# A change to a kernel

A Trainium2 kernel in raw Bass. Each change is traced through the code before it is run; then its result is given, and at the end why.

## The inputs

From the reference program:

~~~python
kernel_name = 'mk_decoder_postln_d1_seqx_r4_22a567'
~~~

The reference program's inputs, by name, type and shape:

~~~text
x: float32 [4, 512, 512]
itok_BxS_13_99985: int32 [4, 512]
ctx_2048: float32 [4, 512, 512]
L0_attn_w_attn: float32 [512, 1536]
L0_attn_b_attn: float32 [1536]
L0_attn_w_proj: float32 [512, 512]
L0_attn_b_proj: float32 [512]
L0_ffn_Wr: float32 [512, 8]
L0_ffn_Wg: float32 [8, 512, 352]
L0_ffn_Wu: float32 [8, 512, 352]
L0_ffn_Wd: float32 [8, 352, 512]
L0_ffn_Sg: float32 [512, 1408]
L0_ffn_Su: float32 [512, 1408]
L0_ffn_Sd: float32 [1408, 512]
L0_ffn_Wsg: float32 [512, 1]
~~~

## The kernel

This version passes the check below. Parts that the changes do not touch are left out, as marked.

~~~python
from contextlib import ExitStack
import numpy as np
import concourse.bass as bass
from concourse import mybir
F32 = mybir.dt.float32
F32R = mybir.dt.float32r
F16 = mybir.dt.float16
BF16 = mybir.dt.bfloat16
I32 = mybir.dt.int32
U32 = mybir.dt.uint32
ALU = mybir.AluOpType
ACT = mybir.ActivationFunctionType
AX = mybir.AxisListType.X
P = 128
# ... lines 15 to 17 left out
def attention_steps(B, QT, NG):
    def product(kind, *at):
        return [(kind, *at, part) for part in range(3)]
    def spread(slots, extra):
        out, taken = [], 0
        for n, s in enumerate(slots):
            out += s
            upto = len(extra) * (n + 1) // len(slots)
            out += extra[taken:upto]
            taken = upto
        return out
    steps = []
# ... lines 30 to 42 stand in the diff
        if s % 4 == 0 and b:
            for i in range(QT):
                fill += product("V", b, i)
        if s % 4 == 1:
            turn = [("XT", b + 1, i) for i in range(QT)] if b + 1 < B else []
            out = [product("PR", b - 1, i) for i in range(QT)] if b else [[]] * QT
            fill += turn[:2] + out[0] + out[1] + out[2] + turn[2:] + out[3]
# ... lines 50 to 58 stand in the diff
        if s + 2 < NG:
            steps += product("Q", s + 2) + p1[:2] + product("K", s + 2) + p1[2:4]
# ... lines 61 to 79 stand in the diff
            if m == 8 and p1:
                one += [("M", s + 1)]
            slots += [one]
# ... lines 83 to 96 stand in the diff
def attention_phase(nc, sems, acc, store, ident, powm, pos, table, x, w_attn, b_attn, w_proj, b_proj, tokens, ctx_w, sorted_x1, sorted_x2):
    B, T, C = x.shape
    H, D = 16, 32
    KC = C // P
    QT = T // P
    G = H // 4
    NG = B * G
    SCALE = float(D) ** -0.5
    AUX = 3 * D
    UNITS = 10
    STACK = 16 * 24
    E = ctx_w.shape[0]
    NT = B * QT
    NS = table.shape[2]
    steps = attention_steps(B, QT, NG)
    SHARED = ("XT", "Q", "K", "V", "PR", "M", "CW", "CNT")
    PARTS = ("Q", "K", "V", "PR")
    bank_of, use_of, uses = {}, {}, [0, 0]
    for s in steps:
        if s[0] in SHARED and (s[0] not in PARTS or s[-1] == 0):
            key = s[:-1] if s[0] in PARTS else s
            n = sum(uses) % 2
            bank_of[key], use_of[key] = n, uses[n]
            uses[n] += 1
    hi_order = {}
# ... lines 122 to 146 left out
    with ExitStack() as ctx:
        def sb(name, shape, dt):
            return ctx.enter_context(nc.sbuf_tensor(f"attn_{name}", shape, dt))
        def sem(name):
            return sems.enter_context(nc.semaphore(f"attn_{name}"))
        WN, XN = KC * 3 * C, KC * T
        w_hi = store[:, 0:WN].rearrange("p (k n) -> p k n", k=KC)
        w_lo = store[:, WN:2 * WN].rearrange("p (k n) -> p k n", k=KC)
# ... lines 155 to 159 left out
        x_in = sb("x_in", [P, 2, C], F32)
        ch_hi = sb("ch_hi", [P, 2, T], F32R)
        ch_lo = sb("ch_lo", [P, 2, T], F32R)
        qS = [sb(f"qS{s}", [P, 4, T], F32R) for s in range(3)]
        kS = [sb(f"kS{s}", [P, 4, T], F32R) for s in range(3)]
        p_f, v_f, y_f, flip = acc[:, 0:UNITS, :], acc[:, UNITS:UNITS + QT, :], acc[:, 14, :], acc[:, 15, :]
        yT_hi = sb("yT_hi", [P, G, T], F32R)
        yT_lo = sb("yT_lo", [P, G, T], F32R)
# ... lines 168 to 176 left out
        rsum = sb("rsum", [P, T // D], F32)
# ... lines 178 to 185 left out
        few = [y_f[:, 64 * n:64 * n + 64] for n in range(8)]
# ... lines 187 to 193 left out
        above = flip[:, 0:(E + 1) * NT].rearrange("p (e t) -> p e t", t=NT)
        pre = flip[:, 128:128 + (NT + 1) * E].rearrange("p (t e) -> p t e", e=E)
        counted = flip[:, 384:384 + 2 * NT * E]
        past = flip[0:1, 256:256 + NS * (E - 1)].rearrange("p (s e) -> p s e", e=E - 1)
        psS = ctx.enter_context(nc.psum_tensor("psS", [P, 2, 512], F32))
        psE = ctx.enter_context(nc.psum_tensor("psE", [P, 2, 512], F32))
# ... lines 200 to 207 stand in the diff
        onehot_done = sem("onehot_done")
        clear1_done = sem("clear1_done")
        clear2_done = sem("clear2_done")
        tid_in = sem("tid_in")
# ... lines 212 to 218 stand in the diff
        bias_in = sem("bias_in")
        x_ready = [sem("x_ready0"), sem("x_ready1")]
        z_in = sem("z_in")
        x0_in = [x_ready[0], x_ready[1], wp_in, wp_in]
        zb_done = sem("zb_done")
        sh_full = [sem("sh_full0"), sem("sh_full1")]
        sh_free = [sem("sh_free0"), sem("sh_free1")]
        hi_done = sem("hi_done")
        stack_in = sem("stack_in")
        s_full = sem("s_full")
# ... lines 229 to 232 left out
        pv_done = sem("pv_done")
        flip_done = sem("flip_done")
        norm_done = sem("norm_done")
        yh_done = sem("yh_done")
        yl_done = sem("yl_done")
# ... lines 238 to 242 left out
        x1_done = sem("x1_done")
        x1_out = sem("x1_out")
        block = ctx.enter_context(nc.Block())
# ... lines 246 to 260 stand in the diff
                      for rows, done in ((sorted_x1, clear1_done), (sorted_x2, clear2_done))
                      for n in range(0, rows.shape[0] // P, 3)]
            n_clear2 = sum(done is clear2_done for _, done, _, _ in pieces)
            def clear():
                rows, done, lo, hi = pieces.pop(0)
                sp.dma_start(rows[lo * P:hi * P, :].rearrange("(n p) c -> p n c", p=P),
                             zero[:].unsqueeze(1).broadcast_to([P, hi - lo, C])).then_inc(done, 16)
            def load_cw(n):
                was = ("XT", B - 1, n + 2) if n < 2 else ("CW", n - 2)
                sp.wait_ge(sh_full[bank_of[was]], use_of[was] + 1)
                sp.dma_start(x_in[:, n % 2, :], ctx_w[n // KC, (n % KC) * P:(n % KC + 1) * P, :]).then_inc(x_ready[n % 2], 16)
            sp.wait_ge(zero_ready, 4)
            for s in steps:
                if s[0] in ("Q", "K") and s[-1] == 2:
                    qk, g = "QK".index(s[0]), s[1]
                    sp.wait_ge(sh_free[bank_of[s[:2]]], use_of[s[:2]] + 1)
                    if g >= 3 and qk == 0:
# ... lines 278 to 283 stand in the diff
                                         part[i * D:(i + 1) * D, qk, :].bitcast(F32)).then_inc(stack_in, 16)
                    if qk == 1 and g % 4 == 2 and g // 4 + 1 < B:
                        load_x(g // 4 + 1, 0)
                        load_x(g // 4 + 1, 1)
                    if (qk, g) == (1, NG - 1):
                        load_cw(0)
# ... lines 290 to 297 stand in the diff
                clear()
            sp.wait_ge(clear2_done, 16 * n_clear2)
            sp.wait_ge(x1_out, 16 * QT * B)
        @block.gpsimd
        def _(pool):
            pool.memset(ident[:], 0.0).then_inc(zero_ready, 1)
            pool.wait_ge(zero_ready, 1)
            pool.affine_select(out=ident[:], in_=ident[:], compare_op=ALU.not_equal, fill=1.0, base=0,
# ... lines 306 to 312 left out
            pool.affine_select(out=mask[:, 3 * P:T], in_=mask[:, 3 * P:T], compare_op=ALU.is_ge, fill=BELOW_ALL, base=0,
                               pattern=[[-1, P]], channel_multiplier=1).then_inc(consts_ready, 1)
            pool.affine_select(out=onehot[:], in_=onehot[:], compare_op=ALU.not_equal, fill=1.0, base=-AUX,
# ... lines 316 to 326 left out
            for s in steps:
                kind = s[0]
                if kind == "P2":
# ... lines 330 to 332 left out
                    blocks = p_f[:, u, :].rearrange("p (a n) -> p a n", n=P)
                    at = blocks[:, 0:1, :] if u < 4 else blocks[:, 0:4:3, :] if u < 8 else blocks[:, 0:4:2, :]
                    pool.affine_select(out=at, in_=at, compare_op=ALU.is_ge, fill=drop, base=0,
                                       pattern=[[0, at.shape[1]], [1, P]], channel_multiplier=-1).then_inc(mask_done, 1)
                elif kind == "YH":
                    g = s[1]
                    pool.wait_ge(yh_done, g + 1)
                    pool.tensor_tensor(yT_lo[:, g % 4, :], y_f, yT_hi[:, g % 4, :].bitcast(F32), ALU.subtract).then_inc(yl_done, 1)
                elif kind == "ZB":
                    b = s[1]
                    if b == 0:
                        pool.wait_ge(bias_in, 48)
                        for i in range(QT):
                            pool.wait_ge(x0_in[i], 16)
                            pool.wait_ge(sh_full[bank_of["XT", 0, i]], use_of["XT", 0, i] + 1)
                    else:
                        pool.wait_ge(z_in, 16 * b)
                    pool.tensor_tensor(z[:], z[:], bp[:].unsqueeze(1).broadcast_to([P, QT, C]), ALU.add).then_inc(zb_done, 1)
# ... lines 351 to 370 left out
        def _(pe):
            pe.wait_ge(ident_done, 1)
            def take(s):
                if first(s):
                    k = key_of(s)
                    if use_of[k]:
                        pe.wait_ge(sh_free[bank_of[k]], use_of[k])
                return psT[:, bank_of[key_of(s)], :]
            def give(s, instruction):
                if closing(s):
                    instruction.then_inc(sh_full[bank_of[key_of(s)]], 1)
            def product(s, lhs, rhs):
                out = take(s)
                a, c = ((0, 0), (1, 0), (0, 1))[s[-1]]
                for k in range(KC):
                    last = pe.matmul(out, lhs[a](k), rhs[c](k), start=(s[-1] == 0 and k == 0), stop=(s[-1] == 2 and k == KC - 1))
                give(s, last)
            for s in steps:
                kind = s[0]
                if kind == "XT":
                    b, i = s[1:]
                    out = take(s)
                    if b:
                        pe.wait_ge(x_ready[i % 2], 16 * (2 * (b - 1) + i // 2 + 2))
                    else:
                        pe.wait_ge(x0_in[i], 16)
                    rows = x_in[:, i % 2, :] if b else z[:, i, :]
# ... lines 398 to 400 left out
                elif kind == "CW":
                    n = s[1]
                    out = take(s)
                    pe.wait_ge(x_ready[n % 2], 16 * (2 * (B - 1) + 2 + n // 2))
                    for c in range(KC):
                        last = pe.transpose(out[:, c * P:(c + 1) * P], x_in[:, n % 2, c * P:(c + 1) * P], ident[:])
                    give(s, last)
                elif kind == "CNT":
# ... lines 409 to 411 left out
                    chosen = sel_b[:].rearrange("p t e -> p (t e)")
                    pe.matmul(out[:, 0:NT * E], below[:], chosen, start=True, stop=True)
                    give(s, pe.matmul(out[:, NT * E:2 * NT * E], all_ones[:], chosen, start=True, stop=True))
# ... lines 415 to 422 stand in the diff
                    product(s, [lambda k: w_hi[:, k, c0:c0 + P], lambda k: w_lo[:, k, c0:c0 + P]],
# ... lines 424 to 438 stand in the diff
                    g, u = s[1:]
                    n = g * UNITS + u
                    if u == 0:
                        pe.wait_ge(stack_in, STACK * (g + 1))
                    if n >= 2:
                        pe.wait_ge(max_done, n - 1)
                    q, k = qS[g % 3], kS[g % 3]
# ... lines 446 to 449 left out
                elif kind == "M":
# ... lines 451 to 456 left out
                elif kind == "P2":
                    g, u = s[1:]
                    n = g * UNITS + u
                    if u == 0:
                        pe.wait_ge(sh_free[bank_of["M", g]], use_of["M", g] + 1)
# ... lines 462 to 470 left out
                elif kind == "PV":
                    g, j = s[1:]
                    if j == 0:
# ... lines 474 to 476 left out
                        if g:
                            pe.wait_ge(norm_done, g)
                        if g % 4 == 0:
                            for i in range(QT):
                                pe.wait_ge(sh_free[bank_of["V", g // 4, i]], use_of["V", g // 4, i] + 1)
                    for to, values in ((psO, lambda i: v_f[:, j, (g % 4) * P + i * D:(g % 4) * P + (i + 1) * D]), (psN, lambda i: ones[:])):
                        for i in range(4):
                            u, c0 = E_AT[j, i]
                            last = pe.matmul(to[i * D:(i + 1) * D, j * P:T], values(i), p_f[:, u, c0:c0 + (QT - j) * P],
                                             start=(j == 0), stop=(j == QT - 1), tile_position=(0, i * D))
                    if j == QT - 1:
                        last.then_inc(pv_done, 1)
        @block.scalar
        def _(act):
            act.dma_start(bqk[:], b_attn[0:2 * C].rearrange("(c p) -> p c", p=P),
                          allow_slow_non_contiguous=True).then_inc(bias_in, 16)
            act.dma_start(tid[:], tokens.rearrange("(t p) -> p t", p=P), allow_slow_non_contiguous=True).then_inc(tid_in, 16)
            act.dma_start(bv[:], b_attn[2 * C:3 * C].partition_broadcast(P)).then_inc(bias_in, 16)
# ... lines 495 to 509 stand in the diff
                    act.copy(cw_hi[:, e, :, k * P:(k + 1) * P],
                             psT[:, bank_of[s], :].rearrange("p (c n) -> p c n", c=KC)).then_inc(hi_done, 1)
                elif kind in ("Q", "K") and s[-1] == 2:
                    g = s[1]
                    qk = "QK".index(kind)
                    act.wait_ge(sh_full[bank_of[s[:2]]], use_of[s[:2]] + 1)
                    if qk == 0 and g:
# ... lines 517 to 522 stand in the diff
                elif kind == "M":
                    act.wait_ge(sh_full[bank_of[s]], use_of[s] + 1)
                    act.mul(qS[s[1] % 3][AUX:AUX + 4, :, :], psT[0:4, bank_of[s], :].unsqueeze(1).broadcast_to([4, 4, T]),
                            -1.0).then_inc(sh_free[bank_of[s]], 1)
                elif kind == "P2":
                    g, u = s[1:]
                    n = g * UNITS + u
# ... lines 530 to 536 stand in the diff
                elif kind == "YH":
                    g = s[1]
                    act.wait_ge(norm_done, g + 1)
                    if g % 4 == 0 and g:
# ... lines 541 to 546 stand in the diff
            def then(ins):
                stage[0] += 1
                ins.then_inc(route, 1)
                dve.wait_ge(route, stage[0])
            def full(ap, shape, at):
# ... lines 552 to 561 stand in the diff
                    dst = (slice(None), slice(None), slice(i * P, (i + 1) * P))
                    dve.wait_ge(hi_done, hi_order[s] + 1)
                    dve.tensor_tensor(xT_lo[dst], psT[:, bank_of[s], :].rearrange("p (k t) -> p k t", k=KC),
                                      xT_hi[dst].bitcast(F32), ALU.subtract).then_inc(sh_free[bank_of[s]], 1)
                elif kind == "CW":
                    e, k = s[1] // KC, s[1] % KC
                    dst = (slice(None), e, slice(None), slice(k * P, (k + 1) * P))
                    dve.wait_ge(hi_done, hi_order[s] + 1)
                    dve.tensor_tensor(cw_lo[dst], psT[:, bank_of[s], :].rearrange("p (c n) -> p c n", c=KC),
                                      cw_hi[dst].bitcast(F32), ALU.subtract).then_inc(sh_free[bank_of[s]], 1)
                elif kind == "RT1":
# ... lines 573 to 577 left out
                    then(last)
                    then(dve.tensor_tensor(sel.rearrange("p t e -> p e t"), above[:, 0:E, :], above[:, 1:E + 1, :], ALU.subtract))
                    dve.tensor_copy(sel_b[:], sel).then_inc(sel_done, 1)
# ... lines 581 to 594 stand in the diff
                    then(dve.memset(ends[:, 0:1], 0.0))
# ... lines 596 to 601 stand in the diff
                    then(dve.tensor_tensor(picked, posf, sel, ALU.mult))
                    then(dve.tensor_reduce(picked1, picked, AX, ALU.add))
                    dve.tensor_copy(pos[:], picked1).then_inc(pos_done, 1)
# ... lines 605 to 608 left out
                elif kind in ("Q", "K") and s[-1] == 2:
                    g = s[1]
                    qk = "QK".index(kind)
                    if s == ("Q", 0, 2):
                        dve.wait_ge(bias_in, 48)
                    dve.wait_ge(hi_done, hi_order[s[:2]] + 1)
# ... lines 615 to 621 stand in the diff
                    dve.tensor_tensor(v_f[:, s[2], :], psT[:, bank_of[s[:3]], :], bv[:], ALU.add).then_inc(sh_free[bank_of[s[:3]]], 1)
                    if s[1] == 0 and s[2] < 3:
                        dve.tensor_copy(kS[s[2]][AUX:AUX + 4, :, :],
                                        onehot[AUX:AUX + 4, :].unsqueeze(2).broadcast_to([4, 4, T])).then_inc(onehot_done, 1)
                elif kind == "P1":
# ... lines 627 to 629 left out
                    for t, i, c0 in s_segments(u):
                        scores = psS[:, n % 2, c0:c0 + (t + 1) * P]
                        last = dve.tensor_tensor_reduce(scores, scores, mask[:, (3 - t) * P:T], 1.0, BELOW_ALL, ALU.add, ALU.max,
# ... lines 633 to 649 stand in the diff
                    if i == 0:
                        dve.wait_ge(zb_done, b + 1)
                    dve.tensor_tensor(z[:, i, :], psT[:, bank_of[s[:3]], :], z[:, i, :], ALU.add).then_inc(sh_free[bank_of[s[:3]]], 1)
                    dve.wait_ge(sh_free[bank_of[s[:3]]], use_of[s[:3]] + 1)
                    dve.bn_stats(stats[:, i, :], z[:, i, :]).then_inc(stats_done, 1)
                elif kind == "LN1":
# ... lines 656 to 660 left out
                elif kind == "LN2":
                    b, i = s[1:]
                    dve.wait_ge(rstd_done, b * QT + i + 1)
                    dve.tensor_scalar(z[:, i, :], z[:, i, :], mv[:, i, 0:1], rstd[:, i:i + 1],
                                      ALU.subtract, ALU.mult).then_inc(x1_done, 1)
def chosen_weights(store, E, KC, C):
    half = E * KC * C
    return (store[:, 0:half].rearrange("p (e k n) -> p e k n", e=E, k=KC),
            store[:, half:2 * half].rearrange("p (e k n) -> p e k n", e=E, k=KC))
# ... lines 670 to 676 left out
def chosen_phase(nc, sems, store, ident, powm, pos, table, acc, x2_in, sorted_x, sorted_y, E):
    NT, C = acc.shape[1:]
    KC = C // P
    NS = table.shape[2]
    with ExitStack() as ctx:
        def sb(name, shape, dt):
            return ctx.enter_context(nc.sbuf_tensor(f"chosen_{name}", shape, dt))
        def sem(name):
            return sems.enter_context(nc.semaphore(f"chosen_{name}"))
        w_hi, w_lo = chosen_weights(store, E, KC, C)
# ... lines 687 to 722 left out
        def _(sp):
            def load_x(s):
                sp.dma_start(xs[:, s % 4, :], sorted_x[s * P:(s + 1) * P, :]).then_inc(xs_in[s % 4], 16)
# ... lines 726 to 744 left out
        def _(pe):
# ... lines 746 to 776 left out
            for s in range(NS):
# ... lines 778 to 782 left out
                was = w
# ... lines 784 to 788 left out
        def _(act):
            def high_x(s):
# ... lines 791 to 793 left out
                act.copy(xT_hi[s % 2][:], psX[:, s % 2, :].rearrange("p (k n) -> p k n", k=KC)).then_inc(x_high, 1)
            high_x(0)
            for s in range(NS):
# ... lines 797 to 805 left out
                act.copy(hT_hi[s % 2][:], psH[:, s % 2, :].rearrange("p (k n) -> p k n", k=KC)).then_inc(h_high, 1)
        @block.vector
        def _(dve):
            def low_x(s):
                dve.wait_ge(x_high, s + 1)
                dve.tensor_tensor(xT_lo[s % 2][:], psX[:, s % 2, :].rearrange("p (k n) -> p k n", k=KC),
                                  xT_hi[s % 2][:].bitcast(F32), ALU.subtract).then_inc(x_low, 1)
# ... lines 813 to 826 left out
            def normalise(s):
                dve.wait_ge(rstd_done, s + 1)
                dve.tensor_scalar(z[:, s % 4, :], z[:, s % 4, :], mv[:, s % 2, 0:1], rstd[:, s % 2:s % 2 + 1],
                                  ALU.subtract, ALU.mult).then_inc(x2_done, 1)
            low_x(0)
            for s in range(NS):
# ... lines 833 to 835 left out
                dve.tensor_tensor(h_f[:, s % 2, :], psG[:, s % 2, :], silu[:, s % 2, :], ALU.mult).then_inc(h_done, 1)
# ... lines 837 to 841 left out
                dve.tensor_tensor(hT_lo[s % 2][:], psH[:, s % 2, :].rearrange("p (k n) -> p k n", k=KC),
                                  hT_hi[s % 2][:].bitcast(F32), ALU.subtract).then_inc(h_low, 1)
# ... lines 844 to 847 left out
def routed_phase(nc, sems, ident, powm, acc, x2_in, out_dram, sorted_x, sorted_y, router, experts, shared):
    NT, C = acc.shape[1:]
    KC = C // P
    E, F, TOP = experts[0].shape[0], experts[0].shape[2], 2
# ... lines 852 to 857 left out
    QN = 512
    NQ = NT * P // QN
    QT = QN // P
    HALF = NQ // 2
    steps = [(q, c) for q in range(NQ) for c in range(CH)]
    PART = HALF * CH
    WG, WD = KC * F, FC * C
    WU = 2 * KC * P
    with ExitStack() as ctx:
        def sb(name, shape, dt):
            return ctx.enter_context(nc.sbuf_tensor(f"routed_{name}", shape, dt))
        def sem(name):
            return sems.enter_context(nc.semaphore(f"routed_{name}"))
# ... lines 871 to 909 left out
        ex, pr, rank, picked, posf, within, total = (wgu[:, 2, 256 + 128 * n:256 + 128 * (n + 1)].rearrange("p (t e) -> p t e", t=NT)
                                                     for n in range(7))
        counted = wgu[:, 2, 256 + 128 * 5:256 + 128 * 7]
        pre = wgu[:, 2, 1216:1216 + (NT + 1) * E].rearrange("p (t e) -> p t e", e=E)
        more = wgu[:, 2, 1408:1408 + E * NT].rearrange("p (e t) -> p e t", e=E)
        before = wgu[:, 2, 1536:1536 + E * E].rearrange("p (e f) -> p e f", e=E)
# ... lines 916 to 970 left out
        x_ready = sem("x_ready")
# ... lines 972 to 996 left out
        def _(sp):
# ... lines 998 to 1008 left out
            def load_x(s):
                sp.dma_start(xs[:, s % 3, :], sorted_x[s * P:(s + 1) * P, :]).then_inc(xs_in[s % 3], 16)
# ... lines 1011 to 1118 left out
        def _(pe):
# ... lines 1120 to 1127 left out
            def moving(q):
                at = (q % HALF) * QN
# ... lines 1130 to 1144 left out
            def shared_up(n):
# ... lines 1146 to 1149 left out
                for m, out in ((0, s_gate[slot]), (1, s_up[slot])):
                    if n == COUNT_AT and m == 1:
                        pe.wait_ge(count_read, 1)
                    at = m * KC * P
# ... lines 1154 to 1176 left out
            def turn_x(s):
                pe.wait_ge(xs_in[s % 3], 16 * (s // 3 + 1))
                if s >= 2:
                    pe.wait_ge(x_ready, s - 1)
# ... lines 1181 to 1183 left out
            def up(s):
                b = entry(pe, t_slot3, s, 2)
                pe.wait_ge(x_ready, s + 1)
                if s >= 2:
                    pe.wait_ge(h_done, s - 1)
                for m, out in ((0, t_gate[s % 2]), (1, t_up[s % 2])):
                    if s < 2 and m == 1:
                        pe.wait_ge(s_read, (HALF - 1) * QT + s + 1)
                    for k in range(KC):
                        at = m * WG + k * F
# ... lines 1194 to 1246 left out
        def _(act):
            def split_up(n):
# ... lines 1249 to 1252 left out
                act.copy(s_hi[:, slot, 0:WU], sraw[:, slot, 0:WU]).then_inc(su_high, 1)
            def split_down(n):
# ... lines 1255 to 1257 left out
                act.copy(s_hi[:, slot, WU:WU + C], sraw[:, slot, WU:WU + C]).then_inc(sd_high, 1)
            def shared_step(n):
# ... lines 1260 to 1269 left out
                act.copy(h_hi[:, slot, :], h_f[:, slot, :]).then_inc(s_h_high, 1)
                if n + 1 < len(steps):
                    split_down(n + 1)
            def turn_x(s):
# ... lines 1274 to 1276 left out
                act.copy(xT_f[:, s % 2], t_x[s % 2].rearrange("p (k n) -> p k n", k=KC)).then_inc(x_ready, 1)
            def split_w(s):
                changed, version, b = entry(act, t_changed, s, 1), entry(act, t_version, s, E - 1), entry(act, t_slot2, s, 1)
                with act.If(changed > 0):
                    act.wait_ge(wdraw_in, ONE + version * 32 + 32)
                    act.copy(wd_hi[:, bass.ds(b, 1), :].rearrange("p a n -> p (a n)"), wdraw[:]).then_inc(wd_high, 1)
            def copy_y(s):
# ... lines 1284 to 1286 left out
                act.copy(y_sb[:, s % 2, :], t_y).then_inc(y_copied, 1)
            for t in range(NT):
                act.wait_ge(turn_full, t + 1)
                at = (t % (HALF * QT)) * P
                act.copy(xT_hi[t // (HALF * QT)][:, :, at:at + P], turned[t % 2].rearrange("p (k n) -> p k n", k=KC)).then_inc(turn_high, 1)
                if t == 0:
                    act.wait_ge(small_in, 32)
                    act.copy(wr_hi[:], wr_raw[:]).then_inc(wr_done, 1)
# ... lines 1295 to 1303 left out
            for s in range(NS):
# ... lines 1305 to 1313 left out
                act.copy(hT_hi[:, s % 2], t_hT[:, 0:FC * P].rearrange("p (k n) -> p k n", k=FC)).then_inc(h_high, 1)
# ... lines 1315 to 1320 left out
        def _(dve):
# ... lines 1322 to 1328 left out
            def route_softmax():
                whole = [P, NT, E]
                then(dve.tensor_reduce(row, lg[:, :, 0:E], AX, ALU.max))
                dve.tensor_tensor(ex, lg[:, :, 0:E], bcast(row, whole, 2), ALU.subtract).then_inc(shifted, 1)
# ... lines 1333 to 1340 left out
            def route_rank(hf):
                HT = NT // 2
                quad = [P, HT, E, E]
                half = pr[:, hf * HT:(hf + 1) * HT, :]
# ... lines 1345 to 1356 left out
            def route_count():
                dve.wait_ge(count_full, 1)
                dve.tensor_copy(counted, s_up[0][:, 0:2 * NT * E]).then_inc(count_read, 1)
# ... lines 1360 to 1397 left out
            def split_up(n):
                slot = n % 2
                dve.wait_ge(su_high, n + 1)
                dve.tensor_tensor(s_lo[:, slot, 0:WU], sraw[:, slot, 0:WU], s_hi[:, slot, 0:WU].bitcast(F32), ALU.subtract).then_inc(su_low, 1)
            def split_down(n):
                slot = n % 2
                dve.wait_ge(sd_high, n + 1)
                dve.tensor_tensor(s_lo[:, slot, WU:WU + C], sraw[:, slot, WU:WU + C], s_hi[:, slot, WU:WU + C].bitcast(F32),
                                  ALU.subtract).then_inc(sd_low, 1)
            def shared_step(n):
# ... lines 1408 to 1411 left out
                dve.tensor_tensor(h_f[:, slot, :], s_up[slot], h_f[:, slot, :], ALU.mult).then_inc(s_h, 1)
                dve.wait_ge(s_h_high, n + 1)
                dve.tensor_tensor(h_lo[:, slot, :], h_f[:, slot, :], h_hi[:, slot, :].bitcast(F32), ALU.subtract).then_inc(s_h_low, 1)
# ... lines 1415 to 1450 left out
            for t in range(NT):
                dve.wait_ge(turn_high, t + 1)
                at = (t % (HALF * QT)) * P
                dst = (slice(None), slice(None), slice(at, at + P))
                half = t // (HALF * QT)
# ... lines 1456 to 1520 left out
def decoder_kernel(nc, x, itok, ctx_w, w_attn, b_attn, w_proj, b_proj, wr, wg, wu, wd, sg, su, sd, wsg, out):
    B, T, C = x.shape
    NT, E, KC = B * T // P, ctx_w.shape[0], C // P
# ... lines 1524 to 1528 left out
    with ExitStack() as keep, ExitStack() as sems:
# ... lines 1530 to 1534 left out
        acc = keep.enter_context(nc.sbuf_tensor("acc", [P, NT, C], F32))
        with ExitStack() as weights:
            store = weights.enter_context(nc.sbuf_tensor("store", [P, 2 * E * KC * C], F32R))
# ... lines 1538 to 1561 left out
~~~

## The check

Each version is built for the chip and then run in the instruction-level simulator with its race detector on. The run must end, and the outputs must be finite and agree with the reference within bounds. A version can fail by a data race, a semaphore race, a deadlock, NaN or inf, wrong values, a read of memory that it has not written, or a refusal by the build. The simulator fills memory that was never written with NaN and refuses most reads of bytes that still belong to an earlier tile. The race detector takes semaphore waits and drains, with what follows from them, as order. Queue order serves between TensorE's matmuls and transposes, except in the row-tile case below; on another engine it does not order a compute instruction's write after an earlier compute instruction's read, whatever the distance. It also counts as data races, when nothing orders them, two engines on one PSUM bank and 32-partition quadrant, reads included; two matmuls from different row tiles of one tiling mode into one bank and quadrant; and two Pool instructions in which different Q7 cores both read or both write the same 16 partitions, the cores being counted from each operand's start partition. A wait on an engine's compute instruction covers its earlier compute instructions. Most reads of SBUF or PSUM bytes last written under another tensor's name are refused, padding included.

## Change 1, to the kernel above

~~~diff
--- before.py
+++ after.py
@@ -30,13 +30,9 @@
     for i in range(QT):
         steps += [("XT", 0, i)]
     steps += product("Q", 0) + product("K", 0) + [("RT1",)]
-    for i in range(QT):
-        steps += product("V", 0, i)
-        if i == 0:
-            steps += [("CNT",)]
-    steps += [("RT2",)]
-    steps += spread([[("P1", 0, u)] for u in range(10)], product("Q", 1) + product("K", 1))
-    steps += [("ZB", 0), ("M", 0)]
+    steps += product("V", 0, 0) + [("CNT",), ("RT2", 0)] + product("V", 0, 1) + [("RT2", 1)] + product("V", 0, 2) + [("RT2", 2)]
+    steps += spread([[("P1", 0, u)] for u in range(10)], product("Q", 1) + product("K", 1) + product("V", 0, 3))
+    steps += [("M", 0)]
     for s in range(NG):
         b = s // 4
         fill = []
@@ -50,9 +46,9 @@
             if b:
                 fill += [("LN1", b - 1, i) for i in range(QT)]
         if s == NG - 2:
-            fill += [("CW", n) for n in range(5)]
+            fill += [("CW", n) for n in range(7)]
         if s == NG - 1:
-            fill += [("CW", n) for n in range(5, 10)]
+            fill += [("CW", n) for n in range(7, 14)]
         pv = [("PV", s - 1, j) for j in range(QT)] if s else []
         p1 = [("P1", s + 1, u) for u in range(10)] if s + 1 < NG else []
         p2 = [("P2", s, u) for u in range(10)]
@@ -61,19 +57,19 @@
         else:
             steps += p1[:4]
         steps += pv
-        if s:
-            steps += [("NORM", s - 1)]
         late = s % 4 == 1 and b > 0
         slots = []
         for m in range(10):
             one = [p2[m]]
             if 4 + m < len(p1):
                 one += [p1[4 + m]]
-            if m == 1 and s and not late:
+            if m < 3 and s:
+                one += [("NORM", s - 1, m)]
+            if m == 3 and s and not late:
                 one += [("YH", s - 1)]
-            if m == 2 and s % 4 == 2 and b:
+            if m == 4 and s % 4 == 2 and b:
                 one += [("LN2", b - 1, i) for i in range(QT)]
-            if m == 4 and s % 4 == 2 and b:
+            if m == 6 and s % 4 == 2 and b:
                 one += [("ST", b - 1, i) for i in range(QT)]
             if m == 1 and s % 4 == 3 and b:
                 one += [("LZ", b)]
@@ -83,14 +79,13 @@
         steps += spread(slots, fill)
         if late:
             steps += [("YH", s - 1)]
-        if s % 4 == 3 and b:
+        if s % 4 == 3:
             steps += [("ZB", b)]
-    steps += [("PV", NG - 1, j) for j in range(QT)] + [("NORM", NG - 1)]
-    steps += [("CW", n) for n in range(10, 13)] + [("YH", NG - 1)] + [("CW", n) for n in range(13, 16)]
     b = B - 1
+    steps += [("PV", NG - 1, j) for j in range(QT)] + [("CW", 14), ("NH", 0), ("CW", 15), ("NH", 1)]
     steps += product("PR", b, 0) + product("PR", b, 1) + [("LN1", b, 0)]
-    steps += product("PR", b, 2) + [("LN1", b, 1), ("LN2", b, 0), ("ST", b, 0)]
-    steps += product("PR", b, 3) + [("LN1", b, 2), ("LN2", b, 1), ("ST", b, 1), ("LN1", b, 3)]
+    steps += product("PR", b, 2) + [("LN2", b, 0), ("LN1", b, 1), ("ST", b, 0)]
+    steps += product("PR", b, 3) + [("LN1", b, 2), ("LN2", b, 1), ("LN1", b, 3), ("ST", b, 1)]
     for i in (2, 3):
         steps += [("LN2", b, i), ("ST", b, i)]
     return steps
@@ -200,8 +195,7 @@
         psO = ctx.enter_context(nc.psum_tensor("psO", [P, 512], F32))
         psN = ctx.enter_context(nc.psum_tensor("psN", [P, 512], F32))
         psT = ctx.enter_context(nc.psum_tensor("psT", [P, 2, 512], F32))
-        raw = [p_f[:, 3 * k:3 * k + 3, :].rearrange("p a n -> p (a n)") for k in range(3)]
-        raw += [v_f[:, 0:3, :].rearrange("p a n -> p (a n)")]
+        raw = [p_f[:, 0:4, :], p_f[:, 4:8, :], v_f]
         ident_done = sem("ident_done")
         zero_ready = sem("zero_ready")
         consts_ready = sem("consts_ready")
@@ -212,7 +206,7 @@
         route = sem("route")
         sel_done = sem("sel_done")
         pos_done = sem("pos_done")
-        w_in = [sem(f"w_in{k}") for k in range(KC)]
+        w_in = [sem(f"w_in{n}") for n in range(4)]
         wp_in = sem("wp_in")
         w_hi_done = sem("w_hi_done")
         w_lo_done = sem("w_lo_done")
@@ -246,15 +240,17 @@
         @block.sync
         def _(sp):
             def load_x(b, i):
-                if (b, i) >= (1, 2):
-                    was = ("XT", b, i - 2) if i >= 2 else ("XT", b - 1, i + 2)
+                if b > 1:
+                    was = ("XT", b - 1, i + 2)
                     sp.wait_ge(sh_full[bank_of[was]], use_of[was] + 1)
                 sp.dma_start(x_in[:, i % 2, :], x[b, i * P:(i + 1) * P, :]).then_inc(x_ready[i % 2], 16)
+            for n in range(2):
+                sp.dma_start(raw[0][:, 2 * n:2 * n + 2, :], w_attn[2 * n * P:(2 * n + 2) * P, 0:C].rearrange("(k p) n -> p k n", p=P)).then_inc(w_in[n], 16)
             for i in range(2):
                 sp.dma_start(z[:, i, :], x[0, i * P:(i + 1) * P, :]).then_inc(x0_in[i], 16)
             sp.dma_start(z[:, 2:4, :], x[0, 2 * P:4 * P, :].rearrange("(t p) c -> p t c", p=P)).then_inc(x0_in[2], 16)
-            for k in range(KC):
-                sp.dma_start(raw[k], w_attn[k * P:(k + 1) * P, :]).then_inc(w_in[k], 16)
+            for n in (1, 2):
+                sp.dma_start(raw[n], w_attn[:, n * C:(n + 1) * C].rearrange("(k p) n -> p k n", p=P)).then_inc(w_in[n + 1], 16)
             sp.wait_ge(w_lo_done, 2)
             sp.dma_start(p_f[:, 0:4, :], w_proj.rearrange("(k p) n -> p k n", p=P)).then_inc(wp_in, 16)
             pieces = [(rows, done, n, min(n + 3, rows.shape[0] // P))
@@ -278,6 +274,8 @@
                         sp.wait_ge(e_full, UNITS * (g - 2))
                     dst = (qS, kS)[qk][g % 3]
                     parts = (ch_hi, ch_hi, ch_lo) if qk == 0 else (ch_hi, ch_lo, ch_hi)
+                    if qk == 1 and g < 2:
+                        continue
                     for r, part in enumerate(parts):
                         for i in range(4):
                             sp.dma_start(dst[r * D:(r + 1) * D, i, :].bitcast(F32),
@@ -290,8 +288,6 @@
                         load_cw(1)
                     if g >= 2 and pieces:
                         clear()
-                if s[0] == "XT" and s[1] and s[2] < 2:
-                    load_x(s[1], s[2] + 2)
                 if s[0] == "CW" and s[1] + 2 < E * KC:
                     load_cw(s[1] + 2)
             while pieces:
@@ -415,8 +411,8 @@
                 elif kind in ("Q", "K"):
                     g = s[1]
                     c0 = "QK".index(kind) * C + (g % 4) * P
-                    if s == ("Q", 0, 0):
-                        pe.wait_ge(w_lo_done, KC)
+                    if s in (("Q", 0, 0), ("K", 0, 0)):
+                        pe.wait_ge(w_lo_done, 2 + "QK".index(kind))
                     if kind == "Q" and g % 4 == 0 and s[-1] == 0:
                         for i in range(QT):
                             pe.wait_ge(sh_free[bank_of["XT", g // 4, i]], use_of["XT", g // 4, i] + 1)
@@ -424,15 +420,19 @@
                             [lambda k: xT_hi[:, k, :], lambda k: xT_lo[:, k, :]])
                 elif kind == "V":
                     t0 = s[2] * P
+                    if s == ("V", 0, 0, 0):
+                        pe.wait_ge(w_lo_done, 4)
                     product(s, [lambda k: xT_hi[:, k, t0:t0 + P], lambda k: xT_lo[:, k, t0:t0 + P]],
                             [lambda k: w_hi[:, k, 2 * C:3 * C], lambda k: w_lo[:, k, 2 * C:3 * C]])
                 elif kind == "PR":
                     b, i = s[1:3]
                     t0 = i * P
+                    if (b, i, s[-1]) == (B - 1, QT // 2, 0):
+                        pe.wait_ge(yl_done, 4 * B + 1)
                     if i == 0 and s[-1] == 0:
                         pe.wait_ge(yl_done, 4 * (b + 1))
                         if b == 0:
-                            pe.wait_ge(w_lo_done, KC + 1)
+                            pe.wait_ge(w_lo_done, 5)
                     product(s, [lambda k: yT_hi[:, k, t0:t0 + P], lambda k: yT_lo[:, k, t0:t0 + P]],
                             [lambda k: wp_hi[:, k, :], lambda k: wp_lo[:, k, :]])
                 elif kind == "P1":
@@ -495,15 +495,21 @@
             act.dma_start(bp[:], b_proj.partition_broadcast(P)).then_inc(bias_in, 16)
             for s in steps:
                 kind = s[0]
+                if s == ("XT", 0, 0):
+                    for n in range(2):
+                        act.wait_ge(w_in[n], 16)
+                        act.copy(w_hi[:, 2 * n:2 * n + 2, 0:C], raw[0][:, 2 * n:2 * n + 2, :]).then_inc(w_hi_done, 1)
                 if s == ("Q", 0, 0):
-                    for k in range(KC):
-                        act.wait_ge(w_in[k], 16)
-                        act.copy(w_hi[:, k, :], raw[k]).then_inc(w_hi_done, 1)
+                    for n in (1, 2):
+                        act.wait_ge(w_in[n + 1], 16)
+                        act.copy(w_hi[:, :, n * C:(n + 1) * C], raw[n]).then_inc(w_hi_done, 1)
                     act.wait_ge(bias_in, 48)
                 if kind == "XT":
                     i = s[2]
                     act.wait_ge(sh_full[bank_of[s]], use_of[s] + 1)
                     act.copy(xT_hi[:, :, i * P:(i + 1) * P], psT[:, bank_of[s], :].rearrange("p (k t) -> p k t", k=KC)).then_inc(hi_done, 1)
+                    if s[1] and i < 2:
+                        act.dma_start(x_in[:, i, :], x[s[1], (i + 2) * P:(i + 3) * P, :]).then_inc(x_ready[i], 16)
                 elif kind == "CW":
                     e, k = s[1] // KC, s[1] % KC
                     act.wait_ge(sh_full[bank_of[s]], use_of[s] + 1)
@@ -517,6 +523,16 @@
                         act.wait_ge(stack_in, STACK * g)
                     act.activation(ch_hi[:, qk, :], psT[:, bank_of[s[:2]], :], ACT.Identity,
                                    bias=bqk[:, qk * G + g % 4:qk * G + g % 4 + 1]).then_inc(hi_done, 1)
+                    if qk == 1 and g < 2:
+                        act.wait_ge(hi_done, hi_order[s[:2]] + 1)
+                        for r in (0, 2):
+                            for i in range(4):
+                                act.dma_start(kS[g % 3][r * D:(r + 1) * D, i, :].bitcast(F32),
+                                              ch_hi[i * D:(i + 1) * D, 1, :].bitcast(F32)).then_inc(stack_in, 16)
+                        act.wait_ge(sh_free[bank_of[s[:2]]], use_of[s[:2]] + 1)
+                        for i in range(4):
+                            act.dma_start(kS[g % 3][D:2 * D, i, :].bitcast(F32),
+                                          ch_lo[i * D:(i + 1) * D, 1, :].bitcast(F32)).then_inc(stack_in, 16)
                     if s == ("K", 0, 2):
                         act.wait_ge(wp_in, 32)
                         act.copy(wp_hi[:], p_f[:, 0:4, :]).then_inc(w_hi_done, 1)
@@ -530,7 +546,7 @@
                     act.wait_ge(e_full, n + 1)
                     if u == 0:
                         if g == 0:
-                            act.wait_ge(w_lo_done, KC + 1)
+                            act.wait_ge(w_lo_done, 5)
                         else:
                             act.wait_ge(pv_done, g)
                     act.activation(p_f[:, u, :], psE[:, n % 2, :], ACT.Exp, scale=SCALE).then_inc(exp_done, 1)
@@ -541,6 +557,10 @@
                         was = ("PR", g // 4 - 1, QT - 1)
                         act.wait_ge(sh_full[bank_of[was]], use_of[was] + 1)
                     act.copy(yT_hi[:, g % 4, :], y_f).then_inc(yh_done, 1)
+                elif kind == "NH":
+                    g, at = NG - 1, slice(s[1] * T // 2, (s[1] + 1) * T // 2)
+                    act.wait_ge(norm_done, g + s[1] + 1)
+                    act.copy(yT_hi[:, g % 4, at], y_f[:, at]).then_inc(yh_done, 1)
         @block.vector
         def _(dve):
             stage = [0]
@@ -552,10 +572,17 @@
                 return ap.unsqueeze(at).broadcast_to(shape)
             for s in steps:
                 kind = s[0]
+                if s == ("XT", 0, 0):
+                    for n in range(2):
+                        part = (slice(None), slice(2 * n, 2 * n + 2), slice(0, C))
+                        dve.wait_ge(w_hi_done, n + 1)
+                        dve.tensor_tensor(w_lo[part], raw[0][:, 2 * n:2 * n + 2, :], w_hi[part].bitcast(F32), ALU.subtract).then_inc(w_lo_done, 1)
+                if s in (("Q", 0, 0), ("K", 0, 0)):
+                    n = 1 + "QK".index(s[0])
+                    part = (slice(None), slice(None), slice(n * C, (n + 1) * C))
+                    dve.wait_ge(w_hi_done, n + 2)
+                    dve.tensor_tensor(w_lo[part], raw[n], w_hi[part].bitcast(F32), ALU.subtract).then_inc(w_lo_done, 1)
                 if s == ("Q", 0, 0):
-                    for k in range(KC):
-                        dve.wait_ge(w_hi_done, k + 1)
-                        dve.tensor_tensor(w_lo[:, k, :], raw[k], w_hi[:, k, :].bitcast(F32), ALU.subtract).then_inc(w_lo_done, 1)
                     dve.wait_ge(consts_ready, 4)
                 if kind == "XT":
                     i = s[2]
@@ -581,14 +608,14 @@
                 elif s == ("CNT",):
                     dve.wait_ge(sh_full[bank_of[s]], use_of[s] + 1)
                     dve.tensor_copy(counted, psT[:, bank_of[s], 0:2 * NT * E]).then_inc(sh_free[bank_of[s]], 1)
-                elif kind == "RT2":
-                    within = counted[:, 0:NT * E].rearrange("p (t e) -> p t e", t=NT)
+                elif s == ("RT2", 0):
                     total = counted[:, NT * E:2 * NT * E].rearrange("p (t e) -> p t e", t=NT)
                     dve.wait_ge(consts_ready, 8)
                     dve.wait_ge(sh_free[bank_of["CNT",]], use_of["CNT",] + 1)
                     then(dve.memset(pre[:, 0, :], 0.0))
                     for t in range(NT):
                         then(dve.tensor_tensor(pre[:, t + 1, :], total[:, t, :], pre[:, t, :], ALU.add))
+                elif s == ("RT2", 1):
                     shape = [P, E, NT]
                     then(dve.tensor_tensor(more, full(pre[:, NT, :], shape, 2), full(iota128, shape, 1), ALU.is_gt))
                     then(dve.tensor_reduce(ntile, more, AX, ALU.add))
@@ -596,6 +623,8 @@
                     for e in range(E):
                         then(dve.tensor_tensor(ends[:, e + 1:e + 2], ends[:, e:e + 1], ntile[:, e:e + 1], ALU.add))
                     then(dve.tensor_scalar(base, ends[:, 0:E], float(P), None, ALU.mult))
+                elif s == ("RT2", 2):
+                    within = counted[:, 0:NT * E].rearrange("p (t e) -> p t e", t=NT)
                     shape = [P, NT, E]
                     then(dve.tensor_tensor(posf, within, pre[:, 0:NT, :], ALU.add))
                     then(dve.tensor_tensor(posf, posf, full(base, shape, 1), ALU.add))
@@ -615,7 +644,7 @@
                     dve.scalar_tensor_tensor(ch_lo[:, qk, :], psT[:, bank_of[s[:2]], :], bqk[:, qk * G + g % 4:qk * G + g % 4 + 1],
                                              ch_hi[:, qk, :].bitcast(F32), ALU.add, ALU.subtract).then_inc(sh_free[bank_of[s[:2]]], 1)
                     if s == ("K", 0, 2):
-                        dve.wait_ge(w_hi_done, KC + 1)
+                        dve.wait_ge(w_hi_done, 5)
                         dve.tensor_tensor(wp_lo[:], p_f[:, 0:4, :], wp_hi[:].bitcast(F32), ALU.subtract).then_inc(w_lo_done, 1)
                 elif kind == "V" and s[-1] == 2:
                     dve.wait_ge(sh_full[bank_of[s[:3]]], use_of[s[:3]] + 1)
@@ -633,17 +662,37 @@
                                                         rowmax[:, g % 2, t, i:i + 1])
                     last.then_inc(max_done, 1)
                 elif kind == "NORM":
-                    g = s[1]
-                    dve.wait_ge(pv_done, g + 1)
-                    dve.transpose(flip, psN[:]).then_inc(flip_done, 1)
-                    dve.wait_ge(flip_done, 3 * g + 1)
-                    dve.reciprocal(rsum[:], flip.rearrange("p (a d) -> p a d", d=D)[:, :, 0]).then_inc(flip_done, 1)
-                    dve.wait_ge(flip_done, 3 * g + 2)
-                    dve.transpose(flip.rearrange("p (a d) -> p a d", d=D), rsum[:].unsqueeze(2).broadcast_to([P, T // D, D])).then_inc(flip_done, 1)
-                    dve.wait_ge(flip_done, 3 * g + 3)
-                    if g:
+                    g, part = s[1:]
+                    if part == 0:
+                        dve.wait_ge(pv_done, g + 1)
+                        dve.transpose(flip, psN[:]).then_inc(flip_done, 1)
+                    elif part == 1:
+                        dve.wait_ge(flip_done, 3 * g + 1)
+                        dve.reciprocal(rsum[:], flip.rearrange("p (a d) -> p a d", d=D)[:, :, 0]).then_inc(flip_done, 1)
+                        dve.wait_ge(flip_done, 3 * g + 2)
+                        dve.transpose(flip.rearrange("p (a d) -> p a d", d=D), rsum[:].unsqueeze(2).broadcast_to([P, T // D, D])).then_inc(flip_done, 1)
+                    else:
+                        dve.wait_ge(flip_done, 3 * g + 3)
+                        if g:
+                            dve.wait_ge(yl_done, g)
+                        dve.tensor_tensor(y_f, psO[:], flip, ALU.mult).then_inc(norm_done, 1)
+                elif kind == "NH":
+                    g, half = NG - 1, s[1]
+                    at, n = slice(half * T // 2, (half + 1) * T // 2), T // D // 2
+                    blocks = flip[:, at].rearrange("p (a d) -> p a d", d=D)
+                    done = 3 * (NG - 1) + 3 * half
+                    if half == 0:
+                        dve.wait_ge(pv_done, g + 1)
                         dve.wait_ge(yl_done, g)
-                    dve.tensor_tensor(y_f, psO[:], flip, ALU.mult).then_inc(norm_done, 1)
+                    dve.transpose(flip[:, at], psN[:, at]).then_inc(flip_done, 1)
+                    dve.wait_ge(flip_done, done + 1)
+                    dve.reciprocal(rsum[:, half * n:(half + 1) * n], blocks[:, :, 0]).then_inc(flip_done, 1)
+                    dve.wait_ge(flip_done, done + 2)
+                    dve.transpose(blocks, rsum[:, half * n:(half + 1) * n].unsqueeze(2).broadcast_to([P, n, D])).then_inc(flip_done, 1)
+                    dve.wait_ge(flip_done, done + 3)
+                    dve.tensor_tensor(y_f[:, at], psO[:, at], flip[:, at], ALU.mult).then_inc(norm_done, 1)
+                    dve.wait_ge(yh_done, g + half + 1)
+                    dve.tensor_tensor(yT_lo[:, g % 4, at], y_f[:, at], yT_hi[:, g % 4, at].bitcast(F32), ALU.subtract).then_inc(yl_done, 1)
                 elif kind == "PR" and s[-1] == 2:
                     b, i = s[1:3]
                     dve.wait_ge(sh_full[bank_of[s[:3]]], use_of[s[:3]] + 1)
~~~

### Trace

1. Hunks in order.
- Steps: RT2 becomes three parts, V(0,3) joins the P1 spread, ZB(0) moves to s=3, CW goes 7/7/2, NORM becomes three parts, NH replaces the last NORM and YH, and the LN tail is reordered.
- `raw` becomes three views: `p_f[:, 0:4]`, `p_f[:, 4:8]`, `v_f`. `w_in` stays at four semaphores.
- sp: `load_x` is simplified, two `w_attn` loads go ahead of the x loads, and two more follow them.
- sp skips the K stacking for g<2 and no longer loads x rows 2 and 3 of later batches. Act takes both over.
- PE: new `w_lo_done` and `yl_done` thresholds.
- act and dve: w_hi/w_lo split by column groups, at XT(0,0), Q(0,0) and K(0,0).
- dve: RT2 parts, NORM parts, NH; act: NH.

2. Weight split counts. Act makes `w_hi_done` 1, 2 at XT(0,0) and 3, 4 at Q(0,0). Dve makes `w_lo_done` 1, 2 at XT(0,0), 3 at Q(0,0) (columns C:2C) and 4 at K(0,0) (columns 2C:3C). PE waits 2 for Q, 3 for K, 4 for V, 5 for PR. The wp half is fifth on both engines. Counts agree.

3. Reuse of `raw`. V(0,0) writes `v_f` only after `sh_full`, which follows PE's wait for 4, so both reads of `raw[2]` are over. Exp writes into `p_f` wait for 5. The w_proj load into `p_f[:, 0:4]` waits for `w_lo_done` 2, after both halves of `raw[0]` were read by dve, and by act through `w_hi_done`. For the data bytes this closes.

4. The same w_proj load and its semaphore. `x0_in = [x_ready[0], x_ready[1], wp_in, wp_in]`, so `z[:, 2:4, :]` raises `wp_in` by 16 and w_proj raises it by another 16. PE waits `wp_in` at 16 before XT(0,2) and XT(0,3). Does anything make the z load land before w_proj is issued? sp issues the two Q-weight loads, the z loads and the two other weight loads, then waits only `w_lo_done` 2.

5. What `w_lo_done` 2 implies before and after.
- Before, dve's w_lo loop stood at ("Q",0,0), behind all four XT steps on dve. Each XT waits `hi_done`, which follows `sh_full`, which for XT(0,2) and XT(0,3) follows PE's `wp_in` 16 wait. So z had landed when w_proj was issued.
- After, the two increments come at ("XT",0,0), ahead of any XT wait. Their chain is `w_in[0]`, `w_in[1]`, act copy, dve subtract. Nothing there touches `wp_in` or z rows 2 and 3.
- The DMAs share sp's queue, but the Trainium skill's page "DMA: Bandwidth & Descriptors" says completion is not FIFO per issuing engine, and that two DMAs in flight sharing one semaphore let a wait pass on a mix of increments. The `wp_in >= 16` waits of PE and of pool's ZB can therefore be met by w_proj increments while z is still arriving. This stands as a semaphore race.

6. Other shared semaphores: `x_ready[0]`. First z row 0 (16), then sp's load_x(1,0) (32), then act's row 2 (48). PE waits 32 for XT(1,0) and 48 for XT(1,2). Act issues row 2 after `sh_full` of XT(b,0), so after PE's wait. sp's load for b=2 waits XT(1,2). CW begins after XT(3,2). For b=1, load_x follows sp's `sh_free` wait for K(2), long after XT(0,0) consumed row 0. Each increment is ordered behind the previous one.

7. `stack_in`. STACK is 24 DMAs: twelve for Q by sp; for K on act, r in (0,2) gives 8 plus 4 of ch_lo, twelve. Could Q(1) DMAs fill in for K(0)? Act waits `stack_in` STACK*g before Q(g)'s activation, so Q(1) is stacked only after all 24. Act waits its own `hi_done` before reading ch_hi and `sh_free` before reading ch_lo. Dve gives that `sh_free` before it waits `w_hi_done` 5, so no cycle forms.

8. RT2 parts. Every cross-part value (`pre`, `ends`, `base`) passes through `then`, whose `stage` persists. `within` is defined in part 2 where it is used. V steps on dve between the parts touch `v_f` and `kS`, not the scratch in y_f and flip.

9. NORM parts. `flip_done` still rises 3 per group. Part 0 of g+1 overwrites flip after `pv_done` g+2, and PE's PV had waited `norm_done` g+1, so the earlier read is ordered. P1 steps in between use psS, `mask` and `rowmax` on dve, not flip.

10. NH with g=15. `flip_done` is 45 after fifteen NORMs; half 0 waits 46 to 48, half 1 waits 49 to 51. `norm_done` 16 and 17, `yh_done` 16 and 17, `yl_done` 16 and 17. PE waits 16 for PR rows 0 and 1, which are columns 0:256, and 17 at i=2. Dve waits `yl_done` 15 before writing y_f. Slot 3 of yT was last read by PR(2,·), whose `sh_full` dve waited on. The transposes work on 256-wide halves, whole 32x32 blocks.

11. CW moved earlier. The last w and xT readers are the K(15) matmuls at s=13; CW starts at s=14, behind them on PE, and act waits CW's `sh_full`. ZB(0) at s=3 still precedes PR(0) at s=5, where dve waits `zb_done` 1. The LN tail keeps each LN1 ahead of its LN2; the LN1 lines are left out.

12. Weighing. Steps 2, 3 and 6 to 11 close. Step 5 does not: the removed order between the z rows and w_proj was what let both share `wp_in`, and the first wait to suffer is PE's for XT(0,2). In simulated time z would probably land first, so values would likely come out right, but the order is missing on every schedule and the detector looks for order. The forecast is a semaphore race on `wp_in`, with a data race on z as the other possible face of it.

Verdict before the run: it fails with a semaphore race (chance of passing: 14 in 100).

### Result

The version failed with a semaphore race.

~~~text
SemaphoreRace: PE (I-1042) waits for semaphore $118 attn_wp_in >= 16, which can be met by SP (I-56) (incremented it to 16) and also by SP (I-60) (incremented it to 32): on hardware the wait may pass after either.
~~~

## Trying a fix

Steps 4 and 5 found this: SP I-56, the load of z[:, 2:4, :], raises attn_wp_in to 16, and SP I-60, the w_proj load, raises it to 32. PE I-1042 waits for 16. SP must see that 16 before it issues w_proj; one wait also covers Pool's ZB(0).

~~~diff
--- before.py
+++ after.py
@@ -253,4 +253,5 @@
                 sp.dma_start(raw[n], w_attn[:, n * C:(n + 1) * C].rearrange("(k p) n -> p k n", p=P)).then_inc(w_in[n + 1], 16)
             sp.wait_ge(w_lo_done, 2)
+            sp.wait_ge(wp_in, 16)
             sp.dma_start(p_f[:, 0:4, :], w_proj.rearrange("(k p) n -> p k n", p=P)).then_inc(wp_in, 16)
             pieces = [(rows, done, n, min(n + 3, rows.shape[0] // P))
~~~

The w_proj increment now follows the z increment that both waits at 16 count, so neither can pass on a mixture, and Act's wait for 32 keeps its total. The z load stands earlier on SP and needs nothing from w_proj, so no cycle forms. The remaining risk is a second fault that the first hid, likely in the moved K stacking, the split NORM, NH or the left-out waits; the printed counts for these agree. Chance of passing: 80 in 100.

The patched version passed the check.

The run confirms that the added wait clears the race; no chip ran the patched version. It cures the fault, and gives up the overlap of the w_proj load with the z load. "SP must see that 16" is too strong: a semaphore of its own for the z load, with act waiting for 16, would also serve. "also covers Pool's ZB(0)" adds nothing: that wait was already ordered after both loads.

## Why change 1 failed

The rule comes from the Trainium skill's DMA page: increments of two DMAs in flight on one semaphore can let a wait pass before the first has landed. A later increment is safe when it is ordered after the wait, or after the increments that the wait counted.

Before the change the first held: the dve loop behind the four XT steps kept w_proj's issue after PE's waits. The patch supplies the second. On a chip PE could read stale z rows (not run).

The trace in hindsight. The forecast was right, and steps 4 and 5 decided it by the cause that the message reports. One detail in step 5 is false: pool's ZB is named among the waits that "can therefore be met by w_proj increments while z is still arriving". ZB(0) now stands at s = 3, behind pool's YH(0), which waits `yh_done` 1. Act raises that only after its own `wp_in` wait of 32, so both loads have landed by then; PE's waits are the exposed ones. The patched version passed, which bears out that the other groups closed as traced. Step 11 leaned on left-out LN1 lines and said so.

To carry over. When a change moves the increments that gate a DMA's issue, check whether that DMA shares a semaphore with an earlier one, and whether the old position was what ordered it after the earlier one's waits, or after the increments that they count.
